# A change to a kernel

A Trainium2 kernel in Tile for eight cores. Each change is traced through the code before it is run; then its result is given, and at the end why.

## The inputs

From the reference program:

~~~python
kernel_name = 'mk_adj_resnorm_d1_adj_r2_fb550d'
_drawn_inputs = setup_float32
def setup_float32(seed: int=0):
    np.random.seed(seed)
    _w = jnp.asarray
    def _rec_inputs():
        import jax
        import jax.numpy as jnp
        _gk = jax.random.key(0)
        x = 7.22e-05 + 1 * jax.random.normal(jax.random.fold_in(_gk, 1), (2048, 512), jnp.float32)
        _w = (1.0 + jnp.arange(2048, dtype=jnp.float32)) ** (-0.5)
        _w = _w / _w.mean()
        _pij = jnp.clip(0.000976562 * _w[:, None] * _w[None, :], 0.0, 1.0)
        _a = jax.random.uniform(jax.random.fold_in(_gk, 2), (2048, 2048)) < _pij
        _a = jnp.logical_or(_a, jnp.swapaxes(_a, -1, -2))
        _a = jnp.logical_or(_a, jnp.eye(2048, dtype=bool))
        _af = _a.astype(jnp.float32)
        _d = jnp.maximum(_af.sum(-1), 1.0) ** (-0.5)
        _af = _af * _d[..., :, None] * _d[..., None, :]
        adj = _af
        return (x, adj)
    x, adj = _rec_inputs()
    def _L0_gnn_setup():
        import jax, jax.numpy as jnp
        import numpy as np
        N = 4096
        D = 512
        def adjacent_mat(adj):
            adj = adj + jnp.eye(adj.shape[0], dtype=adj.dtype)
            deg = jnp.sum(adj, axis=1)
            dinv = jnp.where(deg > 0, deg ** (-0.5), 0.0).astype(adj.dtype)
            return dinv[:, None] * adj * dinv[None, :]
        key = jax.random.key(0)
        k1, k2 = jax.random.split(key)
        x = jax.random.normal(k1, (N, D), dtype=jnp.float32)
        Coefficient2 = 1e-08 * jnp.ones((N, N), dtype=jnp.float32)
        A = jax.random.uniform(k2, (N, N), dtype=jnp.float32)
        return {'x': x, 'Coefficient2': Coefficient2, 'A': A}
    _L0_gnn_all = _L0_gnn_setup()
    _L0_gnn_in = {k: v for k, v in _L0_gnn_all.items() if k in ()}
    del _L0_gnn_all
    return {'x': x, 'adj': adj}
def setup_float32(seed=0):
    import zlib
    import numpy as np
    out = dict(_drawn_inputs(seed))
    spreads = {}
    factors = {}
    for name, (base, spread) in spreads.items():
        noise = np.random.default_rng([zlib.crc32(name.encode()), seed]).standard_normal(out[name].shape)
        drawn = base * np.exp(spread * noise) if base else spread * noise
        out[name] = jnp.asarray(drawn.astype(out[name].dtype))
    for name, factor in factors.items():
        out[name] = (out[name] * factor).astype(out[name].dtype)
    return out
def setup_inputs():
    return {k: jnp.asarray(v).astype(jnp.bfloat16) for k, v in setup_float32(0).items()}
~~~

## The kernel

This version passes the check below.

~~~python
import concourse.bass as bass
import concourse.tile as tile
from concourse import mybir
from concourse.masks import make_identity
BF = mybir.dt.bfloat16
F32 = mybir.dt.float32
ALU = mybir.AluOpType
ACTF = mybir.ActivationFunctionType
AX = mybir.AxisListType
ET = mybir.EngineType
N, D, R, P, M, K = 2048, 512, 256, 128, 2, 16
H = D // 2
G = [list(range(8))]
SYNC = mybir.DependencyInfo(mybir.DependencyClass.Sync, mybir.DependencyReason.DATA)
def input_shard_spec():
    return {}
def kernel(tc, ins, outs):
    nc = tc.nc
    x, adj, out = ins["x"], ins["adj"], outs[0]
    with (
        tc.sbuf_pool(name="sbuf", bufs=1) as sb,
        tc.psum_pool(name="pst", bufs=2) as pst,
        tc.psum_pool(name="ps", bufs=1) as ps,
    ):
        T = lambda shape, dt, name: sb.tile(shape, dt, name=name)
        CH = 4
        xa = [[T([P, 4, H], BF, f"x{h}_{c}") for c in range(CH)] for h in range(2)]
        ar = [T([P, M, 512], BF, f"ar{c}") for c in range(CH)]
        ac = [T([P, 4, R], BF, f"ac{c}") for c in range(CH)]
        at = [T([P, 4, R], BF, f"at{c}") for c in range(CH)]
        s = [T([P, 4, R], BF, f"s{c}") for c in range(CH)]
        sd = [T([P, R], BF, f"sd{k}") for k in range(K)]
        xr = T([P, M, D], BF, "xr")
        u = T([P, M, D], BF, "u")
        part = T([P, 24], F32, "part")
        pall = T([P, 8, 24], F32, "pall")
        w = [[T([P, H], BF, f"w{m}{h}") for h in range(2)] for m in range(M)]
        wall = [[T([P, 8, H], BF, f"wall{m}{h}") for h in range(2)] for m in range(M)]
        o = [T([P, D], BF, f"o{m}") for m in range(M)]
        oall = [T([P, 8, D], BF, f"oall{m}") for m in range(M)]
        xv = x[:, :].rearrange("(k p) d -> p k d", p=P)
        shared = [pall[:]] + [wall[m][h][:] for m in range(M) for h in range(2)] + [oall[m][:] for m in range(M)]
        with (
            tc.collective(replica_groups=G, shared_outs=shared, sems=7) as cc,
            tc.manual_schedule(engines={ET.PE, ET.DVE, ET.Activation, ET.SP}),
        ):
            def gather(dst, src, i):
                inc = cc.remote_dma_broadcast_einops(dst, src, remote_sem=cc.sems[i], repeat="R p f -> S p R f")
                cc.wait_inc(cc.sems[i], inc, acquire=[dst])
            def loadx(h, c, eng=nc.sync):
                return eng.dma_start(out=xa[h][c][:], in_=xv[:, c * 4 : c * 4 + 4, h * H : (h + 1) * H])
            loadx(0, 0)
            pid = nc.sync.partition_id()
            pid_a = nc.scalar.partition_id()
            pid_v = nc.vector.partition_id()
            arv = lambda q: adj[bass.ds(q * R, R), :].rearrange("(m p) j -> p m j", p=P)
            acv = adj[:, bass.ds(pid * R, R)].rearrange("(k p) r -> p k r", p=P)
            gate = None
            for c in range(CH):
                e, q = ((nc.scalar, pid_a), (nc.sync, pid))[c % 2]
                ld = e.dma_start(out=ar[c][:], in_=arv(q)[:, :, c * 512 : (c + 1) * 512])
                if c == 2:
                    gate = ld
            for c in range(2):
                nc.sync.dma_start(out=ac[c][:], in_=acv[:, c * 4 : (c + 1) * 4, :])
            g = nc.sync.dma_start(out=ac[2][:], in_=acv[:, 8:12, :])
            tc.add_manual_dep(g.ins, gate.ins.name, SYNC, reason="pace loads")
            loadx(0, 1)
            nc.sync.dma_start(out=ac[3][:], in_=acv[:, 12:16, :])
            loadx(0, 2)
            loadx(0, 3)
            nc.sync.dma_start(out=xr[:], in_=x[bass.ds(pid * R, R), :].rearrange("(m p) d -> p m d", p=P))
            for c in range(CH):
                loadx(1, c)
            dz = T([P, 512], BF, "dz")
            nc.vector.memset(dz[:], 0.0)
            ones = T([P, 1], BF, "ones")
            nc.vector.memset(ones[:], 1.0)
            eps = T([P, 1], F32, "eps")
            nc.vector.memset(eps[:], 1e-5)
            warm = T([P, 1], F32, "warm")
            nc.scalar.activation(warm[:], eps[:], ACTF.Sqrt)
            ident = T([P, P], BF, "ident")
            make_identity(nc, ident[:])
            ident2 = T([P, P], BF, "ident2")
            nc.vector.tensor_scalar_mul(ident2[:], ident[:], 2.0)
            dm = ps.tile([P, 512], F32, name="dm")
            def dummy(n):
                for _ in range(n):
                    nc.tensor.matmul(dm[:], dz[:, 0:P], dz[:], start=True, stop=True)
            cp = ps.tile([P, 16], F32, name="cp")
            junk = T([P, 512], BF, "junk")
            rp = T([P, M, CH], F32, "rp")
            dummy(8)
            pts = []
            for c in range(CH):
                for k in range(4):
                    for m in range(M):
                        nc.tensor.matmul(
                            cp[:, c * 4 + k : c * 4 + k + 1],
                            ar[c][:, m, k * P : (k + 1) * P],
                            ones[:],
                            start=(m == 0),
                            stop=(m == 1),
                        )
                pt = pst.tile([P, 4, R], BF, name="pt")
                pts.append(pt)
                for k in range(4):
                    for m in range(M):
                        nc.tensor.transpose(
                            pt[:, k, m * P : (m + 1) * P], ar[c][:, m, k * P : (k + 1) * P], ident[:]
                        )
                if c < 2:
                    nc.vector.reduce_sum(rp[:, :, c : c + 1], ar[c][:], AX.X)
                    nc.scalar.copy(at[c][:], pt[:])
                else:
                    nc.vector.reduce_sum(rp[:, 0, c : c + 1], ar[c][:, 0, :], AX.X)
                    nc.scalar.activation(junk[:], ar[c][:, 1, :], ACTF.Copy, accum_out=rp[:, 1, c : c + 1])
            nc.scalar.copy(at[2][:], pts[2][:])
            nc.vector.tensor_copy(part[:, 0:16], cp[:])
            nc.vector.tensor_copy(part[:, 16:24], rp[:].rearrange("p m c -> p (m c)"))
            gather(pall[:], part[:], 0)
            nc.scalar.copy(at[3][:], pts[3][:])
            dummy(6)
            for c in range(2):
                nc.vector.tensor_tensor(s[c][:], at[c][:], ac[c][:], ALU.add)
            csum = T([P, 16], F32, "csum")
            rsum = T([P, 8, M], F32, "rsum")
            deg = T([P, 16], F32, "deg")
            dcl = T([P, 16], F32, "dcl")
            msk = T([P, 16], F32, "msk")
            sq = T([P, 16], F32, "sq")
            dinv = T([P, 16], F32, "dinv")
            dmy = T([P, M], F32, "dmy")
            nc.vector.reduce_sum(csum[:], pall[:, :, 0:16].rearrange("p r k -> p k r"), AX.X)
            nc.vector.reduce_sum(rsum[:], pall[:, :, 16:24].rearrange("p r (m c) -> p r m c", c=CH), AX.X)
            nc.vector.scalar_tensor_tensor(
                deg[:], csum[:], 2.0, rsum[:].rearrange("p r m -> p (r m)"), ALU.add, ALU.add
            )
            nc.vector.tensor_scalar_max(dcl[:], deg[:], 1e-30)
            nc.scalar.activation(sq[:], dcl[:], ACTF.Sqrt)
            nc.vector.tensor_single_scalar(msk[:], deg[:], 0.0, ALU.is_gt)
            nc.vector.reciprocal(sq[:], sq[:])
            nc.vector.tensor_tensor(dinv[:], msk[:], sq[:], ALU.mult)
            def scale(c):
                for k in range(c * 4, c * 4 + 4):
                    nc.vector.tensor_scalar_mul(sd[k][:], s[c][:, k - c * 4, :], dinv[:, k : k + 1])
            scale(0)
            scale(1)
            nc.vector.tensor_copy(dmy[:], dinv[:, bass.ds(pid_v * 2, 2)])
            for c in (2, 3):
                nc.vector.tensor_tensor(s[c][:], at[c][:], ac[c][:], ALU.add)
                scale(c)
            for m in range(M):
                nc.vector.tensor_scalar_mul(u[:, m, :], xr[:, m, :], dmy[:, m : m + 1])
            def mm1(z, m, h, ks, first, last):
                for k in ks:
                    nc.tensor.matmul(
                        z[:],
                        sd[k][:, m * P : (m + 1) * P],
                        xa[h][k // 4][:, k % 4, :],
                        start=(first and k == ks[0]),
                        stop=False,
                    )
                if last:
                    nc.tensor.matmul(z[:], ident2[:], u[:, m, h * H : (h + 1) * H], start=False, stop=True)
            def evac(z, m, h):
                if m == 0:
                    nc.scalar.mul(w[m][h][:], z[:], dmy[:, m : m + 1])
                else:
                    nc.vector.tensor_scalar_mul(w[m][h][:], z[:], dmy[:, m : m + 1])
                gather(wall[m][h][:], w[m][h][:], 1 + 2 * h + m)
            z = [[ps.tile([P, H], F32, name=f"z{m}{h}", tag=f"z{m}") for m in range(M)] for h in range(2)]
            for c in range(CH):
                for m in range(M):
                    mm1(z[0][m], m, 0, range(c * 4, c * 4 + 4), c == 0, c == 3)
            for m in range(M):
                evac(z[0][m], m, 0)
            for m in range(M):
                mm1(z[1][m], m, 1, range(K), True, True)
                evac(z[1][m], m, 1)
            y = [ps.tile([P, D], F32, name=f"y{m}") for m in range(M)]
            def mm2(m, h, mm, first):
                for r in range(8):
                    k = 2 * r + mm
                    nc.tensor.matmul(
                        y[m][:, h * H : (h + 1) * H],
                        at[k // 4][:, k % 4, m * P : (m + 1) * P],
                        wall[mm][h][:, r, :],
                        start=(first and r == 0),
                        stop=False,
                    )
            def fin(m, h):
                nc.tensor.matmul(
                    y[m][:, h * H : (h + 1) * H], ident[:], xr[:, m, h * H : (h + 1) * H], start=False, stop=True
                )
            def norm(m):
                st = T([P, 6], F32, f"st{m}")
                mv = T([P, 2], F32, f"mv{m}")
                sd_ = T([P, 1], F32, f"std{m}")
                rs = T([P, 1], F32, f"rs{m}")
                nc.vector.bn_stats(st[:], y[m][:])
                nc.vector.bn_aggr(mv[:], st[:])
                nc.scalar.activation(sd_[:], mv[:, 1:2], ACTF.Sqrt, bias=eps[:])
                nc.vector.reciprocal(rs[:], sd_[:])
                nc.vector.tensor_scalar(o[m][:], y[m][:], mv[:, 0:1], rs[:], ALU.subtract, ALU.mult)
            ov = out[:, :].rearrange("(r m p) d -> m p r d", r=8, m=M)
            for m in range(M):
                mm2(m, 0, 0, True)
                mm2(m, 0, 1, False)
                fin(m, 0)
            for m in range(M):
                mm2(m, 1, 0, True)
                mm2(m, 1, 1, False)
                fin(m, 1)
                norm(m)
                gather(oall[m][:], o[m][:], 5 + m)
                nc.sync.dma_start(out=ov[m], in_=oall[m][:])
~~~

## The check

Each version is built for the chip and then run in the instruction-level simulator with its race detector on. The run must end, and the outputs must be finite and agree with the reference within bounds. A version can fail by a data race, a semaphore race, a deadlock, NaN or inf, wrong values, a read of memory that it has not written, or a refusal by the build. The simulator fills memory that was never written with NaN and refuses most reads of bytes that still belong to an earlier tile. Tile gives a tile its slot at its first write; tiles of one tag take their slots in the order in which the code first writes them, while other ready work may be reordered; a deadlock over slots is found when the kernel is built.

## Change 1, to the kernel above

~~~diff
--- before.py
+++ after.py
@@ -1,6 +1,6 @@
 import concourse.bass as bass
 import concourse.tile as tile
-from concourse import mybir
+from concourse import libnrt, mybir
 from concourse.masks import make_identity
 BF = mybir.dt.bfloat16
 F32 = mybir.dt.float32
@@ -19,18 +19,17 @@
     x, adj, out = ins["x"], ins["adj"], outs[0]
     with (
         tc.sbuf_pool(name="sbuf", bufs=1) as sb,
-        tc.psum_pool(name="pst", bufs=2) as pst,
+        tc.psum_pool(name="pst", bufs=3) as pst,
         tc.psum_pool(name="ps", bufs=1) as ps,
     ):
         T = lambda shape, dt, name: sb.tile(shape, dt, name=name)
         CH = 4
-        xa = [[T([P, 4, H], BF, f"x{h}_{c}") for c in range(CH)] for h in range(2)]
+        xh = [T([P, K, H], BF, f"x{h}") for h in range(2)]
         ar = [T([P, M, 512], BF, f"ar{c}") for c in range(CH)]
         ac = [T([P, 4, R], BF, f"ac{c}") for c in range(CH)]
         at = [T([P, 4, R], BF, f"at{c}") for c in range(CH)]
         s = [T([P, 4, R], BF, f"s{c}") for c in range(CH)]
         sd = [T([P, R], BF, f"sd{k}") for k in range(K)]
-        xr = T([P, M, D], BF, "xr")
         u = T([P, M, D], BF, "u")
         part = T([P, 24], F32, "part")
         pall = T([P, 8, 24], F32, "pall")
@@ -42,36 +41,27 @@
         shared = [pall[:]] + [wall[m][h][:] for m in range(M) for h in range(2)] + [oall[m][:] for m in range(M)]
         with (
             tc.collective(replica_groups=G, shared_outs=shared, sems=7) as cc,
-            tc.manual_schedule(engines={ET.PE, ET.DVE, ET.Activation, ET.SP}),
+            tc.manual_schedule(engines={ET.PE, ET.DVE, ET.Activation, ET.SP, ET.Pool}),
         ):
             def gather(dst, src, i):
                 inc = cc.remote_dma_broadcast_einops(dst, src, remote_sem=cc.sems[i], repeat="R p f -> S p R f")
                 cc.wait_inc(cc.sems[i], inc, acquire=[dst])
-            def loadx(h, c, eng=nc.sync):
-                return eng.dma_start(out=xa[h][c][:], in_=xv[:, c * 4 : c * 4 + 4, h * H : (h + 1) * H])
-            loadx(0, 0)
+            def loadx(h, k0, k1):
+                return nc.sync.dma_start(out=xh[h][:, k0:k1, :], in_=xv[:, k0:k1, h * H : (h + 1) * H])
+            loadx(0, 0, 6)
             pid = nc.sync.partition_id()
             pid_a = nc.scalar.partition_id()
             pid_v = nc.vector.partition_id()
+            pid_t = nc.tensor.partition_id()
             arv = lambda q: adj[bass.ds(q * R, R), :].rearrange("(m p) j -> p m j", p=P)
             acv = adj[:, bass.ds(pid * R, R)].rearrange("(k p) r -> p k r", p=P)
-            gate = None
+            loada = lambda c: nc.sync.dma_start(out=ac[c][:], in_=acv[:, c * 4 : (c + 1) * 4, :])
             for c in range(CH):
                 e, q = ((nc.scalar, pid_a), (nc.sync, pid))[c % 2]
-                ld = e.dma_start(out=ar[c][:], in_=arv(q)[:, :, c * 512 : (c + 1) * 512])
-                if c == 2:
-                    gate = ld
-            for c in range(2):
-                nc.sync.dma_start(out=ac[c][:], in_=acv[:, c * 4 : (c + 1) * 4, :])
-            g = nc.sync.dma_start(out=ac[2][:], in_=acv[:, 8:12, :])
-            tc.add_manual_dep(g.ins, gate.ins.name, SYNC, reason="pace loads")
-            loadx(0, 1)
-            nc.sync.dma_start(out=ac[3][:], in_=acv[:, 12:16, :])
-            loadx(0, 2)
-            loadx(0, 3)
-            nc.sync.dma_start(out=xr[:], in_=x[bass.ds(pid * R, R), :].rearrange("(m p) d -> p m d", p=P))
-            for c in range(CH):
-                loadx(1, c)
+                e.dma_start(out=ar[c][:], in_=arv(q)[:, :, c * 512 : (c + 1) * 512])
+            for c in range(3):
+                loada(c)
+            late = [loadx(0, 6, 11), loada(3), loadx(0, 11, 16)] + [loadx(1, c * 4, c * 4 + 4) for c in range(CH)]
             dz = T([P, 512], BF, "dz")
             nc.vector.memset(dz[:], 0.0)
             ones = T([P, 1], BF, "ones")
@@ -84,16 +74,15 @@
             make_identity(nc, ident[:])
             ident2 = T([P, P], BF, "ident2")
             nc.vector.tensor_scalar_mul(ident2[:], ident[:], 2.0)
-            dm = ps.tile([P, 512], F32, name="dm")
+            z = [[ps.tile([P, 512], F32, name=f"z{m}{h}") for m in range(M)] for h in range(2)]
             def dummy(n):
                 for _ in range(n):
-                    nc.tensor.matmul(dm[:], dz[:, 0:P], dz[:], start=True, stop=True)
-            cp = ps.tile([P, 16], F32, name="cp")
+                    nc.tensor.matmul(z[1][1][:], dz[:, 0:P], dz[:], start=True, stop=True)
+            cp = ps.tile([P, 16], F32, name="cp", tag="cp")
             junk = T([P, 512], BF, "junk")
             rp = T([P, M, CH], F32, "rp")
-            dummy(8)
-            pts = []
-            for c in range(CH):
+            pts = [None] * CH
+            def colsum(c):
                 for k in range(4):
                     for m in range(M):
                         nc.tensor.matmul(
@@ -103,27 +92,31 @@
                             start=(m == 0),
                             stop=(m == 1),
                         )
-                pt = pst.tile([P, 4, R], BF, name="pt")
-                pts.append(pt)
+            def transp(c):
+                pts[c] = pst.tile([P, 4, R], BF, name="pt", tag="pt")
                 for k in range(4):
                     for m in range(M):
                         nc.tensor.transpose(
-                            pt[:, k, m * P : (m + 1) * P], ar[c][:, m, k * P : (k + 1) * P], ident[:]
-                        )
-                if c < 2:
-                    nc.vector.reduce_sum(rp[:, :, c : c + 1], ar[c][:], AX.X)
-                    nc.scalar.copy(at[c][:], pt[:])
-                else:
-                    nc.vector.reduce_sum(rp[:, 0, c : c + 1], ar[c][:, 0, :], AX.X)
-                    nc.scalar.activation(junk[:], ar[c][:, 1, :], ACTF.Copy, accum_out=rp[:, 1, c : c + 1])
+                            pts[c][:, k, m * P : (m + 1) * P], ar[c][:, m, k * P : (k + 1) * P], ident[:]
+                        )
+            dummy(5)
+            for c in range(CH):
+                colsum(c)
+                if c < 3:
+                    transp(c)
+                nc.vector.reduce_sum(rp[:, 0, c : c + 1], ar[c][:, 0, :], AX.X)
+                nc.scalar.activation(junk[:], ar[c][:, 1, :], ACTF.Copy, accum_out=rp[:, 1, c : c + 1])
+            nc.vector.tensor_copy(part[:, 0:16], cp[:])
+            snd = nc.vector.tensor_copy(part[:, 16:24], rp[:].rearrange("p m c -> p (m c)"))
+            tc.add_manual_dep(late[0].ins, snd.ins.name, SYNC, reason="the exchange goes ahead of these loads")
+            gather(pall[:], part[:], 0)
+            nc.vector.tensor_copy(at[0][:], pts[0][:])
+            nc.scalar.copy(at[1][:], pts[1][:])
+            transp(3)
             nc.scalar.copy(at[2][:], pts[2][:])
-            nc.vector.tensor_copy(part[:, 0:16], cp[:])
-            nc.vector.tensor_copy(part[:, 16:24], rp[:].rearrange("p m c -> p (m c)"))
-            gather(pall[:], part[:], 0)
             nc.scalar.copy(at[3][:], pts[3][:])
             dummy(6)
-            for c in range(2):
-                nc.vector.tensor_tensor(s[c][:], at[c][:], ac[c][:], ALU.add)
+            nc.vector.tensor_tensor(s[0][:], at[0][:], ac[0][:], ALU.add)
             csum = T([P, 16], F32, "csum")
             rsum = T([P, 8, M], F32, "rsum")
             deg = T([P, 16], F32, "deg")
@@ -146,73 +139,101 @@
                 for k in range(c * 4, c * 4 + 4):
                     nc.vector.tensor_scalar_mul(sd[k][:], s[c][:, k - c * 4, :], dinv[:, k : k + 1])
             scale(0)
-            scale(1)
-            nc.vector.tensor_copy(dmy[:], dinv[:, bass.ds(pid_v * 2, 2)])
-            for c in (2, 3):
+            for c in (1, 2, 3):
                 nc.vector.tensor_tensor(s[c][:], at[c][:], ac[c][:], ALU.add)
                 scale(c)
-            for m in range(M):
-                nc.vector.tensor_scalar_mul(u[:, m, :], xr[:, m, :], dmy[:, m : m + 1])
+            nc.vector.tensor_copy(dmy[:], dinv[:, bass.ds(pid_v * 2, 2)])
+            def own(h):
+                for m in range(M):
+                    nc.vector.tensor_scalar_mul(
+                        u[:, m, h * H : (h + 1) * H],
+                        xh[h][:, bass.ds(pid_v * 2 + m, 1), :].rearrange("p o f -> p (o f)"),
+                        dmy[:, m : m + 1],
+                    )
             def mm1(z, m, h, ks, first, last):
                 for k in ks:
                     nc.tensor.matmul(
-                        z[:],
+                        z[:, 0:H],
                         sd[k][:, m * P : (m + 1) * P],
-                        xa[h][k // 4][:, k % 4, :],
+                        xh[h][:, k, :],
                         start=(first and k == ks[0]),
                         stop=False,
                     )
                 if last:
-                    nc.tensor.matmul(z[:], ident2[:], u[:, m, h * H : (h + 1) * H], start=False, stop=True)
+                    nc.tensor.matmul(z[:, 0:H], ident2[:], u[:, m, h * H : (h + 1) * H], start=False, stop=True)
             def evac(z, m, h):
                 if m == 0:
-                    nc.scalar.mul(w[m][h][:], z[:], dmy[:, m : m + 1])
+                    nc.scalar.mul(w[m][h][:], z[:, 0:H], dmy[:, m : m + 1])
                 else:
-                    nc.vector.tensor_scalar_mul(w[m][h][:], z[:], dmy[:, m : m + 1])
+                    nc.vector.tensor_scalar_mul(w[m][h][:], z[:, 0:H], dmy[:, m : m + 1])
                 gather(wall[m][h][:], w[m][h][:], 1 + 2 * h + m)
-            z = [[ps.tile([P, H], F32, name=f"z{m}{h}", tag=f"z{m}") for m in range(M)] for h in range(2)]
+            own(0)
             for c in range(CH):
                 for m in range(M):
                     mm1(z[0][m], m, 0, range(c * 4, c * 4 + 4), c == 0, c == 3)
             for m in range(M):
                 evac(z[0][m], m, 0)
+            own(1)
             for m in range(M):
                 mm1(z[1][m], m, 1, range(K), True, True)
                 evac(z[1][m], m, 1)
-            y = [ps.tile([P, D], F32, name=f"y{m}") for m in range(M)]
-            def mm2(m, h, mm, first):
-                for r in range(8):
-                    k = 2 * r + mm
-                    nc.tensor.matmul(
-                        y[m][:, h * H : (h + 1) * H],
-                        at[k // 4][:, k % 4, m * P : (m + 1) * P],
-                        wall[mm][h][:, r, :],
-                        start=(first and r == 0),
-                        stop=False,
-                    )
-            def fin(m, h):
+            y = [[pst.tile([P, H], F32, name=f"y{m}{h}", tag="pt") for h in range(2)] for m in range(1)]
+            y.append([pst.tile([P, H], F32, name="y10", tag="pt"), ps.tile([P, H], F32, name="y11", tag="cp")])
+            def mm2(m, h):
+                for mm in range(M):
+                    for r in range(8):
+                        k = 2 * r + mm
+                        nc.tensor.matmul(
+                            y[m][h][:],
+                            at[k // 4][:, k % 4, m * P : (m + 1) * P],
+                            wall[mm][h][:, r, :],
+                            start=(mm == 0 and r == 0),
+                            stop=False,
+                        )
                 nc.tensor.matmul(
-                    y[m][:, h * H : (h + 1) * H], ident[:], xr[:, m, h * H : (h + 1) * H], start=False, stop=True
+                    y[m][h][:],
+                    ident[:],
+                    xh[h][:, bass.ds(pid_t * 2 + m, 1), :].rearrange("p o f -> p (o f)"),
+                    start=False,
+                    stop=True,
                 )
+            st = [T([P, 2, 6], F32, f"st{m}") for m in range(M)]
             def norm(m):
-                st = T([P, 6], F32, f"st{m}")
                 mv = T([P, 2], F32, f"mv{m}")
                 sd_ = T([P, 1], F32, f"std{m}")
                 rs = T([P, 1], F32, f"rs{m}")
-                nc.vector.bn_stats(st[:], y[m][:])
-                nc.vector.bn_aggr(mv[:], st[:])
+                nb = T([P, 1], F32, f"nb{m}")
+                nc.vector.bn_aggr(mv[:], st[m][:])
                 nc.scalar.activation(sd_[:], mv[:, 1:2], ACTF.Sqrt, bias=eps[:])
                 nc.vector.reciprocal(rs[:], sd_[:])
-                nc.vector.tensor_scalar(o[m][:], y[m][:], mv[:, 0:1], rs[:], ALU.subtract, ALU.mult)
+                nc.vector.tensor_scalar(nb[:], mv[:, 0:1], rs[:], -1.0, ALU.mult, ALU.mult)
+                nc.scalar.activation(o[m][:, 0:H], y[m][0][:], ACTF.Identity, bias=nb[:], scale=rs[:])
+                nc.vector.tensor_scalar(o[m][:, H:D], y[m][1][:], mv[:, 0:1], rs[:], ALU.subtract, ALU.mult)
             ov = out[:, :].rearrange("(r m p) d -> m p r d", r=8, m=M)
             for m in range(M):
-                mm2(m, 0, 0, True)
-                mm2(m, 0, 1, False)
-                fin(m, 0)
-            for m in range(M):
-                mm2(m, 1, 0, True)
-                mm2(m, 1, 1, False)
-                fin(m, 1)
+                for h in range(2):
+                    mm2(m, h)
+                    nc.vector.bn_stats(st[m][:, h, :], y[m][h][:])
                 norm(m)
-                gather(oall[m][:], o[m][:], 5 + m)
-                nc.sync.dma_start(out=ov[m], in_=oall[m][:])
+            for arm in tc.SwitchCoreId([ET.Pool, ET.SP]):
+                base = arm.logical - arm.logical % 8
+                ph = lambda r: libnrt.logical_to_physical_core_id(base + r, arm.node_id_4)
+                mask = lambda r: libnrt.get_dma_mask_from_physical(ph(r), ph(0))
+                if arm.logical == base:
+                    total = sum(bin(mask(r)).count("1") for r in range(1, 8))
+                    for m in range(M):
+                        nc.sync.dma_start(out=ov[m][:, 0, :], in_=o[m][:])
+                        cc.wait_inc(cc.sems[5 + m], total, acquire=[oall[m][:]])
+                        nc.sync.dma_start(out=ov[m][:, 1:8, :], in_=oall[m][:, 1:8, :])
+                else:
+                    r = arm.logical - base
+                    dst = libnrt.PhysicalAddress.from_phys(ph(0), arm.node_id_4)
+                    for m in range(M):
+                        cc.remote_dma(
+                            oall[m][:, r, :],
+                            o[m][:],
+                            remote_sem=cc.sems[5 + m],
+                            pid=dst.pnc,
+                            routing_id=dst.rid,
+                            dma_engine_mask=mask(r),
+                        )
~~~

### Trace

1. The hunks in order.
 - Import: `libnrt` is added.
 - Pools: `pst` goes from 2 to 3 bufs. `xa` becomes `xh[h]` of [128,16,256] bf16, and `xr` goes.
 - `manual_schedule` also lists Pool.
 - Loads: chunks 0-6, 6-11 and 11-16 of `xh[0]`. The `gate` dependency goes. `late` holds the last seven loads. `pid_t` is new.
 - PSUM: `z` becomes four [128,512] F32 tiles, with the dummies in `z[1][1]`. `cp` has tag "cp".
 - Front: `colsum`, `transp`, row sums split per `m`, `late[0]` tied to `snd`, and `transp(3)` moved behind `at[0]`.
 - Middle: `own(h)` replaces the `xr` reads, and `s[1]` moves later.
 - `y`: four half tiles, three with tag "pt" and one with "cp". `mm2` and `norm` are reworked.
 - Tail: the last all-core gathers become `remote_dma` to the base core, under `SwitchCoreId`.

2. PSUM banks. A `pt` tile is 4*256*2 = 2048 bytes, one bank, so three slots take 3. The four `z` tiles are 512*4 = 2048 bytes each, 4 banks. `cp` pads to 1. That makes 8 of 8 with `dm` gone. `y11` in tag "cp" needs 1024 bytes and fits a bank. SBUF: `xr` (2 KiB) leaves and only small statistics tiles come in.

3. Can slots of tag "pt" cycle? First writes run pts0, pts1, pts2, pts3, y00, y01, y10 over three slots. pts3 needs one of pts0, pts1 and pts2 released, for example pts0 by `nc.vector.tensor_copy(at[0][:], pts[0][:])`. On DVE this follows the two `part` copies, which need `cp` and `rp`. `cp` needs `colsum(3)`, which the loop puts on PE before `transp(3)`. `rp` needs only `ar` and the Activation sums. No edge returns to `transp(3)`. The y tiles need pts1, pts2 and pts3 released by the `at` copies; Activation does those in order before its Sqrt, and `at[3]` waits only on PE. y11 needs `cp` read, long done. No cycle.

4. Does `add_manual_dep(late[0].ins, snd.ins.name, ...)` point an earlier-written load at a later-written copy, and so hang? In the replaced line `g` waited for `gate`, so the first argument waits. SP now has loadx(0,0,6), ar[1], ar[3], ac[0..2], then late[0]. `snd` needs ar[0..3] (Activation issues 0 and 2, SP issues 1 and 3, all ahead of late[0]), `ident` for the intervening PE transposes, and `ones`. Nothing before `snd` reads `ac[3]`, `xh` chunks 6-15, or `xh[1]`. DVE's first `ac` read, `s[0]`, uses ac[0]. Acyclic, although how the builder treats a forward edge is not printed.

5. `cp` accumulation. Each column does `start=(m == 0)` and then accumulates at once at m=1. The PSUM page says a start clears the whole bank's bits but not data, and finished columns need no bits. Column 0 and column 15 behave alike. `mm1` into z[0][0] and z[0][1] interleaves, but in separate banks. z[1][1]'s dummies finish before k=0 restarts it with start=True, on the same in-order PE. Columns 256-511 of z are never read.

6. Who writes `rp`? For c=0..3, DVE writes rp[:,0,c] and Activation rp[:,1,c]; all eight values precede `snd`. `junk` is rewritten by Activation only and never read. `part` columns 0-15 and 16-23 are both filled before the gather.

7. Own rows of x. Row block q*256 + m*128 + p is `xv` chunk 2q+m, and `bass.ds(pid_v * 2 + m, 1)` reaches 0..15. Slice [128,1,256] rearranged gives [128,256], matching `u` and the matmul's 256 columns. The index is known only at run time, so does a read overtake a late load? `xh[h]` is one tile, so tile history covers all its chunk writes. PE uses `pid_t`, DVE `pid_v`; each reads its own engine's register. Partitions are still dim 0. `dmy` is written on DVE before `own(0)`, and `evac` also follows it.

8. `mm2(m, h)`: 16 matmuls with start at mm=0, r=0, then the identity matmul closes. r=0 uses k=0, r=3 with mm=1 uses k=7, the last k=15, so at[3], slice 3. wall[0][h] and wall[1][h] are both acquired by gathers 1+2h and 2+2h. Each group has its own bank, so bits cannot collide.

9. `norm`: two bn_stats of 256 columns fill st[m][:,0] and st[m][:,1] before bn_aggr, and equal halves give the full mean and variance. `nb` = mean*rs*(-1). Identity with scale=rs and bias=nb gives (y-mean)*rs, the same as the DVE half. ScalarE takes [P,1] scale and bias and reads PSUM. The halves are in different banks.

10. Pool in program order. make_identity comes first, with the sends and waits after it. If a wait blocks Pool, the next send is delayed on every core alike; gather i never needs data from gather i+1, so no cross-core ring forms.

11. Tail on the base core. For m=0: o[0] goes to row block 0, wait on sems[5] for `total`, then oall[0][:,1:8,:] to blocks 1..7. For m=1 it uses sems[6]. Senders r=1..7 write oall[m][:,r,:]; slot 0 is never written and never read. `total` sums popcounts of mask(r), and each sender passes the same mask(r), computed from the same base and node. One wait needs every increment, so no partial count can meet it. Whether `remote_dma` adds exactly one per mask bit is not printed. The Trainium skill's DMA page does describe each participating engine posting +1, with remaining increments written by the issuer in the local HWDGE case; the explicit mask fits the count but does not prove it.

12. Do remote writes race with earlier use of oall? Nothing touches oall on the base before, and it stays in `shared_outs`. `o[m]` is written by Activation and DVE ahead of the switch, whose instructions run on Pool and SP and depend on it.

13. Cores 1..7 no longer write `out`. Before, every core wrote all of it. Whether the check takes the base core's copy or each core's is not printed; if each, unwritten memory would be NaN. `input_shard_spec` shows nothing for outputs.

14. Weighing: on-core dataflow, banks and slots close. The riskiest new access is the base core's read of oall[m][:,1:8,:], closed by `cc.wait_inc(cc.sems[5 + m], total, acquire=[oall[m][:]])` provided increments equal mask bits. Two residual doubts, that count and the single-core output, rest on unseen lines. A pass is forecast.

Verdict before the run: it passes the check (chance of passing: 72 in 100).

### Result

The version passed the check.

## Why change 1 passed

A near version failed with a data race:

~~~text
concourse.bass_interp.WorkerRaceCondition: Worker process crashed during simulation: 1 (exit code 1)
Worker 1 raised bass_rust.RaceCondition: Multi-core race on oall0_150: prior op issued by core 0, current op issued by core 6 (detected on core 0)
WRITE(oall0_150) without proper synchronization with prior op WRITE(oall0_150) which is core 0 Pool instruction #8, but this WRITE is only synchronized with core 0 Pool instructions through #7.
Prior Instruction I-195 :  PL Memset wait:S[DMAHOSTGEN0_88]>=16 out=[dt.bfloat16@oall0_150_set:[[4096, 128], [1, 4096]]] mode=Const constant=0  update:S[Pool_88]++1 layer=timed_kernel
[cut]
~~~

From that version to this one:

~~~diff
--- before.py
+++ after.py
@@ -75,6 +75,4 @@
             ident2 = T([P, P], BF, "ident2")
             nc.vector.tensor_scalar_mul(ident2[:], ident[:], 2.0)
-            for m in range(M):
-                nc.gpsimd.memset(oall[m][:], 0.0)
             z = [[ps.tile([P, 512], F32, name=f"z{m}{h}") for m in range(M)] for h in range(2)]
             def dummy(n):
@@ -218,11 +216,14 @@
                     nc.vector.bn_stats(st[m][:, h, :], y[m][h][:])
                 norm(m)
-            for arm in tc.SwitchCoreId([ET.Pool]):
+            for arm in tc.SwitchCoreId([ET.Pool, ET.SP]):
                 base = arm.logical - arm.logical % 8
                 ph = lambda r: libnrt.logical_to_physical_core_id(base + r, arm.node_id_4)
                 mask = lambda r: libnrt.get_dma_mask_from_physical(ph(r), ph(0))
                 if arm.logical == base:
-                    for m in range(M):
-                        cc.wait_inc(cc.sems[5 + m], sum(bin(mask(r)).count("1") for r in range(1, 8)), acquire=[oall[m][:]])
+                    total = sum(bin(mask(r)).count("1") for r in range(1, 8))
+                    for m in range(M):
+                        nc.sync.dma_start(out=ov[m][:, 0, :], in_=o[m][:])
+                        cc.wait_inc(cc.sems[5 + m], total, acquire=[oall[m][:]])
+                        nc.sync.dma_start(out=ov[m][:, 1:8, :], in_=oall[m][:, 1:8, :])
                 else:
                     r = arm.logical - base
@@ -237,5 +238,2 @@
                             dma_engine_mask=mask(r),
                         )
-            for m in range(M):
-                nc.sync.dma_start(out=ov[m][:, 0, :], in_=o[m][:])
-                nc.sync.dma_start(out=ov[m][:, 1:8, :], in_=oall[m][:, 1:8, :])
~~~

The place most likely to break is the base core's `oall[m]`: seven other cores write into it by `cc.remote_dma`, and that core then reads it. Two things must hold.

First, no access to `oall[m]` on the base core may come before the remote writes unless the senders are ordered after it. In the passing version no local instruction writes `oall`. The near version had `nc.gpsimd.memset(oall[m][:], 0.0)`, and its run stopped on that: the prior WRITE is a `PL Memset` with `constant=0`, core 0 Pool instruction #8, while core 6's WRITE is synchronized only through #7. The message names the pair, and it supplies the rule.

Second, the read must follow all seven arrivals. `cc.wait_inc(cc.sems[5 + m], total, acquire=[oall[m][:]])` holds no engine; it makes this core's later accesses to `oall[m]` wait for the count. The store `out=ov[m][:, 1:8, :]` comes after it in the same arm and reads only slots 1 to 7, the slots that are sent. Slot 0, which nobody sends, goes out from `o[m]`.

The near version stored after the join instead; the message does not concern that.

On a chip. No chip run of this version is shown, and a pass in the simulator leaves that open.

The trace in hindsight. Step 12 decided it: "Nothing touches oall on the base before", which is where the near version broke; step 11 has the reading side.

Step 10 is false where it places the waits on Pool ("If a wait blocks Pool"), though its conclusion that no ring forms stands. In this kernel `wait_inc` without `block_collective=True` executes nothing and holds no engine.

Step 4's "intervening PE transposes" holds: PE order puts transposes 0 to 2 ahead of the last `colsum`, so `snd` does depend on `ident`.

Steps 4, 11 and 13 rested on unprinted lines. The pass settles for the simulator that the forward edge builds, that `total` matches the increments, and that output stored by the base core alone is accepted.

To carry over. When an all-core gather is replaced by remote writes into one core, check that no local instruction on the receiver touches the target buffer without an order to the senders, and that its read follows a `wait_inc` acquiring that buffer.
